# A change to a kernel

A Trainium2 kernel in raw Bass. Each change is traced through the code before it is run; then its result is given, and at the end why.

## The inputs

From the reference program:

~~~python
kernel_name = 'mk_perceiver_d4_seqx_r8_7ef273'
~~~

The reference program's inputs, by name, type and shape:

~~~text
x: float32 [64, 32, 128]
ctx_1024: float32 [64, 257, 128]
L0_xattn_W1: float32 [128, 128]
L0_xattn_b1: float32 [128]
L0_xattn_W2: float32 [128, 128]
L0_xattn_b2: float32 [128]
L0_xattn_gamma: float32 [128]
L0_xattn_beta: float32 [128]
L0_attn_A_log: float32 [128, 16]
L0_attn_D_param: float32 [128]
L0_attn_W_delta: float32 [128, 128]
L0_attn_b_delta: float32 [128]
L0_attn_W_B: float32 [128, 16]
L0_attn_W_C: float32 [128, 16]
L0_attn_W_router: float32 [128, 4]
L0_attn_Wg: float32 [4, 128, 256]
L0_attn_Wu: float32 [4, 128, 256]
L0_attn_Wd: float32 [4, 256, 128]
L0_attn_wn_exp: float32 [4, 256]
L0_attn_norm_w: float32 [128]
L0_ffn_router_w: float32 [128, 4]
L0_ffn_router_b: float32 [4]
L0_ffn_wq: float32 [4, 128, 128]
L0_ffn_bq: float32 [4, 128]
L0_ffn_wk: float32 [4, 128, 128]
L0_ffn_bk: float32 [4, 128]
L0_ffn_wv: float32 [4, 128, 128]
L0_ffn_bv: float32 [4, 128]
L0_ffn_wo: float32 [4, 128, 128]
L0_ffn_bo: float32 [4, 128]
L1_xattn_edge_index: int32 [2, 16]
L1_xattn_Wq: float32 [128, 128]
L1_xattn_bq: float32 [128]
L1_xattn_Wk: float32 [128, 128]
L1_xattn_bk: float32 [128]
L1_xattn_Wv: float32 [128, 128]
L1_xattn_bv: float32 [128]
L1_attn_w_q: float32 [128, 128]
L1_attn_w_k: float32 [128, 128]
L1_attn_w_v: float32 [128, 128]
L1_attn_w_o: float32 [128, 128]
L1_ffn_w12: float32 [8, 256, 128]
L1_ffn_w3: float32 [8, 128, 128]
L1_ffn_shared_w1: float32 [512, 128]
L1_ffn_shared_w2: float32 [512, 128]
L1_ffn_shared_w3: float32 [128, 512]
L1_ffn_router_w: float32 [8, 128]
L1_ffn_expert_bias: float32 [8]
L2_xattn_hW: float32 [128, 128]
L2_xattn_hb: float32 [128]
L2_xattn_cW: float32 [128, 128]
L2_xattn_cb: float32 [128]
L2_xattn_qW: float32 [128, 128]
L2_xattn_qb: float32 [128]
L2_xattn_kW: float32 [128, 128]
L2_xattn_kb: float32 [128]
L2_xattn_vW: float32 [128, 128]
L2_xattn_vb: float32 [128]
L2_xattn_oW: float32 [128, 128]
L2_xattn_ob: float32 [128]
L2_attn_wq: float32 [128, 128]
L2_attn_bq: float32 [128]
L2_attn_wk: float32 [128, 128]
L2_attn_bk: float32 [128]
L2_attn_wv: float32 [128, 128]
L2_attn_bv: float32 [128]
L2_attn_wo: float32 [128, 128]
L2_attn_bo: float32 [128]
L2_ffn_gate_w: float32 [16, 128]
L2_ffn_w1: float32 [16, 128, 512]
L2_ffn_w2: float32 [16, 512, 128]
L3_xattn_ln1_g: float32 [128]
L3_xattn_ln1_b: float32 [128]
L3_xattn_ln2_g: float32 [128]
L3_xattn_ln2_b: float32 [128]
L3_xattn_Wq: float32 [128, 1024]
L3_xattn_Wkv: float32 [128, 2048]
L3_xattn_Wo: float32 [1024, 128]
L3_attn_w_qkvw: float32 [128, 512]
L3_attn_w_out: float32 [128, 128]
L3_ffn_ln1_g: float32 [128]
L3_ffn_ln1_b: float32 [128]
L3_ffn_ln2_g: float32 [128]
L3_ffn_ln2_b: float32 [128]
L3_ffn_Wq: float32 [128, 128]
L3_ffn_Wk: float32 [128, 128]
L3_ffn_Wv: float32 [128, 128]
L3_ffn_Wo: float32 [128, 128]
L3_ffn_Wg: float32 [128, 8]
L3_ffn_W1: float32 [8, 128, 512]
L3_ffn_b1: float32 [8, 512]
L3_ffn_W2: float32 [8, 512, 128]
L3_ffn_b2: float32 [8, 128]
~~~

## The kernel

This version passes the check below. Parts that the changes do not touch are left out, as marked.

~~~python
from contextlib import ExitStack
import numpy as np
import concourse.bass as bass
from concourse import mybir
F32 = mybir.dt.float32
BF16 = mybir.dt.bfloat16
I32 = mybir.dt.int32
ALU = mybir.AluOpType
ACT = mybir.ActivationFunctionType
AXX = mybir.AxisListType.X
P = 128
NB, S, D = 64, 32, 128
NTOK = NB * S
NT = NTOK // P
BT = P // S
# ... lines 16 to 19 left out
H, HD = 16, 8
HG = 4
NG = H // HG
# ... lines 23 to 56 left out
    layer, _, work = name.partition("_")
# ... lines 58 to 61 left out
        self.tally, self.engine, self.count, self.seen, self.n = tally, engine, {}, {}, 0
    def done(self, name, key, by=1):
        t, sem = self.tally, f"{self.engine}_{work_of(name)}"
        self.count[sem] = self.count.get(sem, 0) + by
        assert not t.dry or (name, key) not in t.at, (name, key)
        t.at[name, key] = sem, self.count[sem]
        return t.sem(sem), by
    def step(self):
        self.n += 1
        return self.done(f"{self.engine}_step", self.n)
    def prev(self):
        return f"{self.engine}_step", self.n
    def due(self, *events):
        out = {}
        for event in events:
            if event is None:
                continue
            name, key = event
            if any(isinstance(k, int) and k < 0 for k in (key if isinstance(key, tuple) else (key,))):
                continue
            sem, value = ("any", 1) if self.tally.dry else self.tally.at[event]
            if value > max(self.seen.get(sem, 0), out.get(sem, 0)):
                out[sem] = value
        if self.tally.dry:
            return []
        self.seen.update(out)
        return [(self.tally.sem(sem), value) for sem, value in out.items()]
# ... lines 89 to 91 left out
    def take(self, *shape, parts=P):
        n = int(np.prod(shape))
        lo = self.at
        self.at += n
        assert self.at <= self.hi, ("region full", self.at, self.hi)
        ap = self.arena[0:parts, lo:lo + n]
        if len(shape) == 2:
            ap = ap.rearrange("p (a b) -> p a b", a=shape[0])
        if len(shape) == 3:
            ap = ap.rearrange("p (a b c) -> p a b c", a=shape[0], b=shape[1])
        return ap
# ... lines 103 to 126 left out
    return sum(w for _, w in pack)
# ... lines 128 to 133 left out
def spread(ap, shape, *axes):
    for ax in axes:
        ap = ap.unsqueeze(ax)
    return ap.broadcast_to(shape)
# ... lines 138 to 149 left out
        self.PS = stack.enter_context(nc.psum_tensor("PS", [P, 8, 512], F32))
# ... lines 151 to 155 left out
        self.C = columns(CONST_PACK, self.const_words)
# ... lines 157 to 175 left out
def norm_stats_dve(e, T, tag, q, src, eps, small, ready=None, twice=False, by_act=False, key=None):
# ... lines 177 to 197 left out
    e.reciprocal(s1, s0).then_inc(*T.step())
# ... lines 199 to 204 left out
def norm_apply_dve(e, T, tag, q, dst, src, small, gamma=None, beta=None, twice=False, key=None):
# ... lines 206 to 228 left out
def norm_dve(e, T, tag, dst, src, eps, small, ready=None, gamma=None, beta=None, twice=False):
# ... lines 230 to 241 left out
def norm_pool(e, T, g, tag, small, twice=False, qs=range(NQ)):
# ... lines 243 to 246 left out
    norm_pool(e, T, g, tag, small, qs=(q,))
# ... lines 248 to 266 left out
    for _ in range(n):
# ... lines 268 to 272 left out
def cols_pe(e, T, g, tag, src, free, banks, ready=None, warm=(0, 0, 0, 0), qs=range(NQ)):
# ... lines 274 to 283 left out
        free[b] = cols(tag, q)
# ... lines 285 to 291 left out
def cols_act(e, T, g, tag, dst, banks, by_position=False, qs=range(0, NQ, 2)):
    for q in qs:
# ... lines 294 to 296 left out
        e.copy(o, i).then_inc(*T.done("cols_act", (tag, q)))
def cols_dve(e, T, g, tag, dst, banks, by_position=False, qs=range(1, NQ, 2)):
# ... lines 299 to 303 left out
def lin_pe(e, T, g, tag, w_, src, free, banks, ready, qs=range(NQ)):
# ... lines 305 to 310 left out
        free[b] = lin(tag, q)
def lin_act(e, T, g, tag, dst, banks, bias=None, qs=range(0, NQ, 2)):
    n = dst.shape[0]
    for q in qs:
# ... lines 315 to 317 left out
        if bias is None:
            e.copy(o, i).then_inc(*T.done("lin_act", (tag, q)))
        else:
            e.activation(o, i, ACT.Identity, bias=bias).then_inc(*T.done("lin_act", (tag, q)))
def lin_dve(e, T, g, tag, dst, banks, bias=None, qs=range(1, NQ, 2)):
# ... lines 323 to 339 left out
    free[b] = after
# ... lines 341 to 347 left out
    free[b] = ("shift", tag)
# ... lines 349 to 352 left out
def soft_dve(e, T, tag, x, n, small):
# ... lines 354 to 363 left out
    e.reciprocal(small, small).then_inc(*T.step())
# ... lines 365 to 406 left out
def rows_to_x_dve(e, T, g, tag, b, q, bias=None, tmp=None):
# ... lines 408 to 428 left out
        norm_pool(e, T, self.g, self.n, self.g.small, qs=(q,))
    def start_dve(self, e, T, by_position=False):
# ... lines 431 to 437 left out
    def start_pe(self, e, T, free, fill=None):
# ... lines 439 to 443 left out
        cols_pe(e, T, g, self.n, g.XN, free, range(4), warm=warm, qs=range(NQ - 1))
        if fill is not None:
            fill()
        cols_pe(e, T, g, self.n, g.XN, free, range(4), warm=warm, qs=(NQ - 1,))
    def start_act(self, e, T, by_position=False):
# ... lines 449 to 458 left out
class CrossAttention:
# ... lines 460 to 465 left out
    def __init__(self, g, tag, room, qT, scale, O, slots, shift=None, unread=0, turned=False):
# ... lines 467 to 472 left out
        self.pT = [room.take(2 * P) for _ in range(2)]
# ... lines 474 to 500 left out
    def pe(self, e, T, free, ready, more, steps, idle, first=None):
        g, tag, PS = self.g, self.tag, self.g.PS
# ... lines 503 to 566 left out
    def act(self, e, T, more, steps, first=None):
        g, tag, PS = self.g, self.tag, self.g.PS
# ... lines 569 to 574 left out
        def keys_out(i):
            for w in T.due(("x_key_turn", (tag, i)), ("x_scores", (tag, i - 3))):
                e.wait_ge(*w)
            e.copy(self.kT[i % 3], PS[:, self.TURN_BANK, :]).then_inc(*T.done("x_kT_act", (tag, i)))
# ... lines 579 to 584 left out
        for i in range(steps):
# ... lines 586 to 589 left out
            if i < NT:
                for w in T.due(("x_turned", (tag, i)), ("x_sum", (tag, i - 2))):
                    e.wait_ge(*w)
                e.copy(self.pT[i % 2], PS[:, 3, 0:2 * P]).then_inc(*T.done("x_pT", (tag, i)))
# ... lines 594 to 599 left out
    def dve(self, e, T, more, steps):
        tag, PS = self.tag, self.g.PS
# ... lines 602 to 617 left out
        def output(i):
# ... lines 619 to 621 left out
            e.reciprocal(st[:, 3:4], st[:, 2:3]).then_inc(*T.step())
# ... lines 623 to 644 left out
        room = g.room(0)
# ... lines 646 to 661 left out
        g, W, free = self.g, self.g.W, dict.fromkeys(range(8))
# ... lines 663 to 690 left out
        cols_act(e, T, g, 0, g.XT, self.COLS, qs=(0,))
# ... lines 692 to 774 left out
class L0Attn(Layer):
# ... lines 776 to 781 left out
        room = g.room(1)
# ... lines 783 to 785 left out
        self.rest = [room.take(QW) for _ in range(2)]
# ... lines 787 to 819 left out
        g, PS, SN, E, F = self.g, self.g.PS, self.SN, self.E, self.F
        W, free = g.W, dict.fromkeys(range(8))
# ... lines 822 to 912 left out
    def act(self, e, T):
        g, PS, SN, E = self.g, self.g.PS, self.SN, self.E
# ... lines 915 to 919 left out
        def prepare(q, k):
            c, r = cut(q), self.rest[q % 2]
            if k == 0:
                for w in T.due(("a0_bc", q)):
                    e.wait_ge(*w)
                e.copy(parts[0:96, c], PS[0:96, self.MB, :]).then_inc(*T.done("a0_high", q))
            if k == 2:
                for w in T.due(("a0_rest", q)):
                    e.wait_ge(*w)
                e.copy(parts[32:64, c], r[32:64]).then_inc(*T.step())
                e.copy(parts[64:96, c], r[64:96]).then_inc(*T.done("a0_middle", q))
# ... lines 931 to 934 left out
            if k == 4:
# ... lines 936 to 940 left out
                e.copy(parts[64:96, c], r[64:96]).then_inc(*T.done("a0_parts", q))
# ... lines 942 to 956 left out
        for i in range(self.STEPS):
# ... lines 958 to 969 left out
            if q is not None:
                for w in T.due(("a0_yturned", q)):
                    e.wait_ge(*w)
                e.copy(quarter(self.acc, q), four(PS[:, self.DB, :])).then_inc(*T.done("a0_acc", q))
# ... lines 974 to 1039 left out
    def dve(self, e, T):
        g, PS, SN, E, F = self.g, self.g.PS, self.SN, self.E, self.F
# ... lines 1042 to 1045 left out
        def prepare(q, k):
            c, r = cut(q), self.rest[q % 2]
# ... lines 1048 to 1074 left out
        def route(q, part):
# ... lines 1076 to 1091 left out
            e.reciprocal(soft, soft).then_inc(*T.step())
# ... lines 1093 to 1121 left out
            e.reciprocal(soft, soft).then_inc(*T.step())
# ... lines 1123 to 1128 left out
        for i in range(self.STEPS):
# ... lines 1130 to 1177 left out
            if n is not None:
                q, x = self.place(n)
                rows = slice(4 * q, 4 * q + 4)
# ... lines 1181 to 1202 left out
class HeadAttention:
    def __init__(self, g, tag, room, qT, kT, ready, xT, wv, scale, OT, *, key_mask=None, block=None, softcap=None,
                 bias_col=None, bias_row=None, repeated=None, keepall=False):
        self.g, self.tag, self.qT, self.kT, self.ready, self.xT = g, tag, qT, kT, ready, xT
        self.wv, self.scale, self.OT, self.key_mask, self.block = wv, scale, OT, key_mask, block
        self.softcap, self.bias_col, self.bias_row, self.repeated = softcap, bias_col, bias_row, repeated
        self.keepall = keepall
        self.kB = [room.take(BT * HG * S) for _ in range(3)]
        if repeated is None:
            self.xR = [room.take(BT * HG * S) for _ in range(3)]
        self.pr = [room.take(H, S) for _ in range(NT if keepall else 3)]
        self.pT = [room.take(NG * P) for _ in range(2)]
        self.vB = [room.take(BT * D) for _ in range(3)]
        self.mx, self.sm = room.take(NT, H), room.take(NT, H)
        self.rest = room
    def output(self, q):
        return "h_out", (self.tag, 4 * q + 3)
    def score_bank(self, i):
        return NG * (i % 2) if self.keepall else 0
    def tile(self, i):
        return self.repeated[i] if self.repeated is not None else self.xR[i % 3]
    def pe_scores(self, e, T, free, i):
        g, PS, at0 = self.g, self.g.PS, self.score_bank(i)
        for w in T.due(*free_of(free, at0), ("h_keys", (self.tag, i)), *self.ready(i // 4)):
            e.wait_ge(*w)
        for n in range(NG):
            r = slice(S * n, S * n + S)
# ... lines 1230 to 1233 left out
        for n in range(NG if self.key_mask is not None else 0):
            k = e.matmul(PS[:, at0 + n, 0:P], self.block, spread(self.key_mask(i), [P, HG, S], 1), start=False, stop=True)
        k.then_inc(*T.done("h_scores", (self.tag, i)))
        free[at0] = ("h_less" if self.softcap is None else "h_tanh"), (self.tag, i)
        for n in range(1, NG):
            free[at0 + n] = free[at0]
    def pe_values(self, e, T, free, i):
        PS, b, x = self.g.PS, 4 + i % 2, self.tile(i)
# ... lines 1242 to 1246 left out
        free[b] = ("h_biased" if self.bias_row is not None else "h_masked"), (self.tag, i)
    def pe_turn(self, e, T, free, i):
        PS, p = self.g.PS, self.pr[i % len(self.pr)].rearrange("p (g h) k -> p g (h k)", g=NG)
        for w in T.due(free[6], ("h_normal", (self.tag, i))):
            e.wait_ge(*w)
        for n in range(NG):
            k = e.transpose(PS[:, 6, P * n:P * n + P], p[:, n, :], self.g.C["ident"])
        k.then_inc(*T.done("h_turned", (self.tag, i)))
        free[6] = ("h_pT", (self.tag, i))
    def pe_average(self, e, T, free, i):
        PS = self.g.PS
        for w in T.due(free[7], ("h_pT", (self.tag, i)), ("h_masked", (self.tag, i))):
            e.wait_ge(*w)
        for j in range(BT):
            for n in range(NG):
                k = e.matmul(PS[S * n:S * n + S, 7, S * j:S * j + S], self.vB[i % 3][:, D * j + S * n:D * j + S * n + S],
                             self.pT[i % 2][:, P * n + S * j:P * n + S * j + S], start=True, stop=True)
        k.then_inc(*T.done("h_average", (self.tag, i)))
        free[7] = ("h_out", (self.tag, i))
    def pe(self, e, T, free, fill=None):
# ... lines 1267 to 1276 left out
    def dve_less(self, e, T, i):
        g, tag, at0 = self.g, self.tag, self.score_bank(i)
        sc = g.PS[:, at0:at0 + NG, 0:P].rearrange("p g (h k) -> p g h k", h=HG)
        p = self.pr[i % len(self.pr)]
        if self.softcap is None:
            m4 = self.mx[:, i, :].rearrange("p (g h) -> p g h", g=NG)
# ... lines 1283 to 1287 left out
            e.tensor_tensor(p.rearrange("p (g h) k -> p g h k", g=NG), sc, spread(m4, [P, NG, HG, S], 3),
                            ALU.subtract).then_inc(*T.done("h_less", (tag, i)))
        else:
            for w in T.due(("h_tanh", (tag, i))):
                e.wait_ge(*w)
            e.scalar_tensor_tensor(out=p, in0=p, scalar=self.softcap, in1=spread(g.C["causal"], [P, H, S], 1),
# ... lines 1294 to 1299 left out
            e.tensor_tensor(p, p, spread(self.mx[:, i, :], [P, H, S], 2), ALU.subtract).then_inc(*T.done("h_less", (tag, i)))
    def dve_values(self, e, T, i):
        tag = self.tag
        v = self.vB[i % 3].rearrange("p (g h d) -> p g h d", h=HG, d=HD)
        own = spread(spread(self.g.C["rowmask"], [P, BT * NG, HG], 1), [P, BT * NG, HG, HD], 3)
# ... lines 1305 to 1307 left out
        if self.bias_row is None:
            e.tensor_tensor(v, src.rearrange("p (g h d) -> p g h d", h=HG, d=HD), own,
                            ALU.mult).then_inc(*T.done("h_masked", (tag, i)))
        else:
            e.tensor_tensor(four(self.vB[i % 3]), four(src), spread(self.bias_row, [P, BT, D], 1),
# ... lines 1313 to 1316 left out
    def dve(self, e, T, fill=None):
        tag = self.tag
        for i in range(NT + 2):
            if 0 <= i - 1 < NT:
# ... lines 1321 to 1326 left out
                e.reciprocal(sm, sm).then_inc(*T.done("h_total", (tag, i - 1)))
# ... lines 1328 to 1332 left out
    def act_repeat(self, e, T, i):
        d4 = self.tile(i).rearrange("p (b h k) -> p b h k", b=BT, h=HG)
# ... lines 1335 to 1338 left out
        e.copy(d4, spread(x3, [P, BT, HG, S], 2)).then_inc(
            *T.done("h_repeated", (self.tag if self.repeated is None else "shared", i)))
    def act_exp(self, e, T, i):
        tag, p = self.tag, self.pr[i % len(self.pr)]
        if self.softcap is not None:
            sc = self.g.PS[:, 0:NG, 0:P].rearrange("p g (h k) -> p g h k", h=HG)
            for n in range(NG):
                for w in T.due(("h_scores", (tag, i)), ("h_turned", (tag, i - 3))):
                    e.wait_ge(*w)
                k = e.activation(p.rearrange("p (g h) k -> p g h k", g=NG)[:, n], sc[:, n], ACT.Tanh,
                                 scale=self.scale / self.softcap)
# ... lines 1350 to 1352 left out
        if self.softcap is None:
# ... lines 1354 to 1356 left out
    def act_turned(self, e, T, i):
        for w in T.due(("h_turned", (self.tag, i)), ("h_average", (self.tag, i - 2))):
            e.wait_ge(*w)
        e.copy(self.pT[i % 2], self.g.PS[:, 6, :]).then_inc(*T.done("h_pT", (self.tag, i)))
    def act_out(self, e, T, i):
        o, ps = self.OT[:, P * i:P * i + P], self.g.PS[:, 7, 0:P]
        for w in T.due(("h_average", (self.tag, i))):
            e.wait_ge(*w)
        if self.bias_col is None:
            e.copy(o, ps).then_inc(*T.done("h_out", (self.tag, i)))
        else:
            e.activation(o, ps, ACT.Identity, bias=self.bias_col).then_inc(*T.done("h_out", (self.tag, i)))
    def act(self, e, T, fill=None):
# ... lines 1370 to 1383 left out
    def pool_keys(self, e, T, i):
        src = self.kT[:, P * i:P * i + P].rearrange("p (b k) -> p b k", b=BT)
        dst = self.kB[i % 3].rearrange("p (b h k) -> p b h k", b=BT, h=HG)
        for w in T.due(*self.ready(i // 4), ("h_scores", (self.tag, i - 3))):
            e.wait_ge(*w)
        for b in range(BT):
            k = e.tensor_tensor(dst[:, b], spread(src[:, b, :], [P, HG, S], 1), spread(self.g.C["headmask"], [P, HG, S], 2),
                                ALU.mult)
        k.then_inc(*T.done("h_keys", (self.tag, i)))
    def pool_normal(self, e, T, i, ready):
        p = self.pr[i % len(self.pr)]
        for w in T.due(ready):
            e.wait_ge(*w)
        e.tensor_tensor(p, p, spread(self.sm[:, i, :], [P, H, S], 2), ALU.mult).then_inc(*T.done("h_normal", (self.tag, i)))
    def pool_start(self, e, T):
        self.pool_keys(e, T, 0)
        self.pool_keys(e, T, 1)
    def pool(self, e, T):
        for i in range(NT + 2):
            if 0 <= i - 1 < NT:
                self.pool_normal(e, T, i - 1, ("h_total", (self.tag, i - 1)))
# ... lines 1405 to 1411 stand in the diff
        self.N = len(parts) * NT
# ... lines 1413 to 1421 stand in the diff
        return "h_out", (self.tag, NT * x + 4 * q + 3)
    def done(self, m):
        x, i = divmod(m - 6, NT)
        return (x, i // 4) if i % 4 == 0 and 0 <= x < len(self.parts) else None
    def pe(self, e, T, free, more):
        g, tag, PS = self.g, self.tag, self.g.PS
        def scores(m):
            (qT, kT, ready, keys, wv, mask), i = self.part(m)
            for w in T.due(*free_of(free, 0), ("h_keys", (tag, m)), *ready(i // 4)):
                e.wait_ge(*w)
            for n in range(NG):
                r = slice(S * n, S * n + S)
# ... lines 1434 to 1437 left out
            for n in range(NG if mask is not None else 0):
                k = e.matmul(PS[:, n, 0:P], self.block, spread(mask(i), [P, HG, S], 1), start=False, stop=True)
            k.then_inc(*T.done("h_scores", (tag, m)))
            for n in range(NG):
                free[n] = ("h_less" if self.softcap is None else "h_tanh"), (tag, m)
        def values(m):
            wv, i = self.parts[m // NT][4].rearrange("p (n h d) -> p h n d", n=NG, h=HG), m % NT
            for w in T.due(free[4]):
                e.wait_ge(*w)
            for j in range(BT):
                for h in range(HG):
                    k = e.matmul(PS[S * h:S * h + S, 4, S * j:S * j + S].rearrange("p (n d) -> p n d", n=NG),
                                 self.xT[:, P * i + S * j:P * i + S * j + S], wv[:, h], start=True, stop=True)
            k.then_inc(*T.done("h_values", (tag, m)))
            free[4] = ("h_masked", (tag, m))
        def turn(m):
            p = self.pr[m % 3].rearrange("p (g h) k -> p g (h k)", g=NG)
            for w in T.due(free[6], ("h_exp", (tag, m))):
                e.wait_ge(*w)
            for n in range(NG):
                k = e.transpose(PS[:, 6, P * n:P * n + P], p[:, n, :], g.C["ident"])
# ... lines 1459 to 1479 stand in the diff
            if m >= self.N:
                idle_pe(e, T, g, free, 0, 1)
            more(m)
            if 0 <= m - 2 < self.N:
                average(m - 2)
    def dve(self, e, T, more):
        g, tag, PS = self.g, self.tag, self.g.PS
        def less(m):
            sc = PS[:, 0:NG, 0:P].rearrange("p g (h k) -> p g h k", h=HG)
            m4 = self.mx[m % 3].rearrange("p (g h) -> p g h", g=NG)
            for w in T.due(("h_scores", (tag, m))):
                e.wait_ge(*w)
            e.tensor_reduce(m4, sc, AXX, ALU.max).then_inc(*T.step())
            for w in T.due(T.prev(), ("h_turned", (tag, m - 3))):
                e.wait_ge(*w)
# ... lines 1495 to 1507 stand in the diff
                e.wait_ge(*w)
            e.tensor_tensor(self.pT[m % 2].rearrange("p (a q) -> p a q", q=S), PS[:, 6, :].rearrange("p (a q) -> p a q", q=S),
                            spread(g.C["causal"], wide, 1), ALU.mult).then_inc(*T.done("h_pT", (tag, m)))
        for m in range(self.N + 3):
            if m < self.N and self.softcap is None:
                less(m)
            if 0 <= m - 1 < self.N and self.softcap is not None:
                turned(m - 1)
            if 0 <= m - 2 < self.N:
                divide(m - 2)
            more(m)
# ... lines 1519 to 1532 stand in the diff
                    for w in T.due(("h_scores", (tag, m)), ("h_turned", (tag, m - 3))):
                        e.wait_ge(*w)
# ... lines 1535 to 1544 stand in the diff
                e.copy(self.pT[(m - 1) % 2], PS[:, 6, :]).then_inc(*T.done("h_pT", (tag, m - 1)))
            more(m)
    def pool(self, e, T, more, first=None, then=None):
        tag = self.tag
        def keys(m):
            (qT, kT, queries, ready, wv, mask), i = self.part(m)
            src = kT[:, P * i:P * i + P].rearrange("p (b k) -> p b k", b=BT)
            dst = self.kB[m % 3].rearrange("p (b h k) -> p b h k", b=BT, h=HG)
            for w in T.due(*ready(i // 4), ("h_scores", (tag, m - 3))):
                e.wait_ge(*w)
            for b in range(BT):
                k = e.tensor_tensor(dst[:, b], spread(src[:, b, :], [P, HG, S], 1), spread(self.g.C["headmask"], [P, HG, S], 2),
# ... lines 1557 to 1563 stand in the diff
        keys(0)
        keys(1)
        if then is not None:
            then()
        for m in range(self.N + 3):
            if m + 2 < self.N:
                keys(m + 2)
            more(m)
class L0Ffn(Layer):
    n, E, unread = 2, 4, 8
    def __init__(self, g):
        self.g = g
        E, W = self.E, g.W
        room = g.room(2)
        self.qT, self.OT = [g.XN.rearrange("p t d -> p (t d)"), room.take(NTOK)], room.take(NTOK)
# ... lines 1579 to 1586 left out
        self.heads = HeadStream(g, "f0", late, [
            (self.qT[x % 2], self.kT[x % 2], lambda q, x=x: [self.made(0, x, q), ("f0_mask", x)],
             lambda q, x=x: [self.made(1, x, q)], W["f0_wv"][:, self.of(x)], lambda i, x=x: self.diag[x][:, i, :]) for x in range(E)], g.XT, 0.5, self.OT, self.block)
        self.room = Region(g.arena, room.at, room.hi)
    def of(self, x):
        return slice(D * x, D * x + D)
# ... lines 1593 to 1604 left out
    def pe(self, e, T):
        g, W, E, free = self.g, self.g.W, self.E, dict.fromkeys(range(8))
# ... lines 1607 to 1611 left out
        def project(x, k, q, banks):
            name, dst, w_, b_ = self.projection(k, x)
            lin_pe(e, T, g, (name, x), w_, g.XT, free, banks, lambda q: [cols(2, q)], qs=(q,))
# ... lines 1615 to 1618 left out
        b = self.heads.BANK
# ... lines 1620 to 1624 left out
        free[b] = ("f0_bias", 0)
        def more(m):
# ... lines 1627 to 1629 left out
            if self.heads.done(m) is not None:
                x, q = self.heads.done(m)
                rows_pe(e, T, g, ("f0_o", x), self.OT, W["f0_wo"][:, self.of(x)], q, b, free, [self.heads.output(x, q)],
                        ("f0_biased", 4 * x + q))
        self.heads.pe(e, T, free, more)
    def act(self, e, T):
        g = self.g
        self.start_act(e, T)
        def project(x, k, q, banks):
            name, dst, w_, b_ = self.projection(k, x)
# ... lines 1640 to 1644 left out
        def more(m):
            if self.piece(m) is not None:
                project(*self.piece(m), (self.heads.BANK,))
# ... lines 1648 to 1666 left out
    def dve(self, e, T):
# ... lines 1668 to 1675 left out
        def project(x, k, q, banks):
            name, dst, w_, b_ = self.projection(k, x)
# ... lines 1678 to 1695 left out
        def more(m):
            if m == 0:
                for w in T.due(("f0_bias_out", 0)):
                    e.wait_ge(*w)
                e.tensor_tensor(self.bias, four(g.PS[:, self.heads.BANK, :]), W["f0_bo"].rearrange("p (x d) -> p x d", x=E),
# ... lines 1701 to 1703 left out
            if self.piece(m) is not None:
                project(*self.piece(m), (self.heads.BANK,))
            if self.heads.done(m) is not None:
# ... lines 1707 to 1710 left out
                e.tensor_tensor(self.tmp[o % 2], four(g.PS[:, self.heads.BANK, :]), spread(self.bias[:, x, :], [P, 4, D], 1),
# ... lines 1712 to 1730 left out
        room = g.room(3)
# ... lines 1732 to 1739 left out
        g, W, free = self.g, self.g.W, dict.fromkeys(range(8))
# ... lines 1741 to 1794 left out
        room = g.room(6)
# ... lines 1796 to 1804 left out
        g, W, free = self.g, self.g.W, dict.fromkeys(range(8))
# ... lines 1806 to 1814 left out
        free[7] = ("x2_kc", 0)
# ... lines 1816 to 1911 left out
        PS, b, hT, x = self.g.PS, self.bank(n), self.hT[n % 2], self.places[n][0]
# ... lines 1913 to 1919 left out
        free[b] = ("e_weighed", (self.tag, n))
# ... lines 1921 to 1935 left out
class L1Attn(Layer):
    n = 4
    KINDS = ("k", "q")
    def __init__(self, g):
        self.g = g
        room = g.room(4)
        self.dst = [room.take(NTOK), room.take(NTOK)]
        self.rows, self.ms = [room.take(NT, D) for _ in range(2)], [room.take(NT, H) for _ in range(2)]
        self.squares = [room.take(4 * H, HD) for _ in range(2)]
        self.OT = room.take(NTOK)
        self.heads = HeadStream(g, 4, room, [(self.dst[1], self.dst[0], lambda q: [cols("a1_q", q)], lambda q: [cols("a1_k", q)],
                                              g.W["a1_wvT"], None)], g.XT, float(1.0 / np.sqrt(np.float32(HD))), self.OT,
                                softcap=50.0)
# ... lines 1949 to 1958 left out
    def pe(self, e, T):
        g, W, free = self.g, self.g.W, dict.fromkeys(range(8))
# ... lines 1961 to 1968 left out
        def more(m):
            b = self.heads.BANK
# ... lines 1971 to 1976 left out
    def act(self, e, T):
        g = self.g
        self.start_act(e, T)
        for n in range(2 * NQ + 1):
            if n < 2 * NQ:
# ... lines 1982 to 1987 left out
                e.copy(quarter(self.rows[n % 2], q), four(ps)).then_inc(*T.done("a1_rows", n))
            if n:
# ... lines 1990 to 1992 left out
                e.activation(mq, mq, ACT.Sqrt, scale=1.0 / HD, bias=g.C["eps_root"]).then_inc(*T.done("a1_sqrt", n - 1))
# ... lines 1994 to 1999 left out
    def pool(self, e, T):
        def normal(pieces):
            for n in pieces:
# ... lines 2003 to 2005 left out
                e.tensor_tensor(r, r, spread(self.mean_squares(n), [P, 4 * H, HD], 2), ALU.mult).then_inc(*T.done("a1_normal", n))
# ... lines 2007 to 2011 left out
    def dve(self, e, T):
        g = self.g
        self.start_dve(e, T)
        for n in range(2 * NQ + 1):
# ... lines 2016 to 2020 left out
            if n:
# ... lines 2022 to 2024 left out
                e.reciprocal(mq, mq).then_inc(*T.done("a1_root", n - 1))
# ... lines 2026 to 2037 left out
class L1Ffn(Layer):
# ... lines 2039 to 2042 left out
        room = g.room(5)
        self.sc, self.sel, self.work = room.take(NT, E), room.take(NT, E), room.take(NT, E)
        self.room = Region(g.arena, room.at, room.hi)
# ... lines 2046 to 2061 left out
    def pe(self, e, T):
        g, W, free = self.g, self.g.W, dict.fromkeys(range(8))
# ... lines 2064 to 2069 left out
        before = None
        for part, n, at in self.order:
            x, q = part.places[n]
            for f in range(part.n_hidden):
                k = at + f
                b = 2 * (k % 3)
                for b, w_, name, after in zip((b, b + 1), self.weights(x, f), ("f1_gate", "f1_up"), ("f1_silu", "f1_hidden")):
                    for w in T.due(free[b], cols(5, q)):
                        e.wait_ge(*w)
                    e.matmul(g.PS[:, b, :], w_, g.XT[:, cut(q)], start=True, stop=True).then_inc(*T.done(name, k))
# ... lines 2080 to 2087 left out
    def act(self, e, T):
        g = self.g
        self.start_act(e, T)
        for q in (0, 2):
            for w in T.due(("rows_out", ("f1_r", q))):
                e.wait_ge(*w)
            e.copy(quarter(self.sc, q), four(g.PS[:, 4 + q, 0:4 * self.E])).then_inc(*T.done("f1_logit_act", q))
# ... lines 2095 to 2113 left out
    def dve(self, e, T):
# ... lines 2115 to 2125 left out
        e.reciprocal(sc, sc).then_inc(*T.step())
# ... lines 2127 to 2135 left out
        before = None
# ... lines 2137 to 2155 left out
class L2Attn(Layer):
# ... lines 2157 to 2161 left out
        room = g.room(7)
        self.qT, self.kT, self.OT = room.take(NTOK), room.take(NTOK), room.take(NTOK)
# ... lines 2164 to 2170 left out
        g, W, h, free = self.g, self.g.W, self.heads, dict.fromkeys(range(8))
# ... lines 2172 to 2178 left out
        for b, src, ready, name, after in ((0, h.mx.rearrange("p t h -> p (t h)"), ("h_less", (7, NT - 1)), "a2_best_turned", "a2_best"),
                                           (1, self.sel.rearrange("p a s -> p (a s)"), ("a2_sel", 0), "a2_sel_turned", "a2_chosen")):
# ... lines 2181 to 2218 left out
    def dve(self, e, T):
# ... lines 2220 to 2236 left out
        e.reciprocal(h.sm, h.sm).then_inc(*T.done("a2_sel", 0))
# ... lines 2238 to 2245 left out
class L2Ffn(Layer):
# ... lines 2247 to 2254 left out
        room = g.room(8)
        room.hi -= L3Cross.EARLY
        self.back, self.slot, self.gate = room.take(NT, D), room.take(NT).bitcast(I32), room.take(NT)
# ... lines 2258 to 2262 left out
        self.room = Region(g.arena, room.at, room.hi)
# ... lines 2264 to 2266 left out
        self.before = [room.take(NT, E), room.take(NT, E)]
# ... lines 2268 to 2301 left out
        g, W, E, CAP, HC, free = self.g, self.g.W, self.E, self.CAP, self.HC, dict.fromkeys(range(8))
# ... lines 2303 to 2310 left out
        free[0] = ("f2_place", 0)
# ... lines 2312 to 2341 left out
        self.after.free = free
    def act(self, e, T):
        g, E = self.g, self.E
        self.start_act(e, T)
        for q in (0, 2):
            for w in T.due(("rows_out", ("f2_r", q))):
                e.wait_ge(*w)
            e.copy(quarter(self.probs, q), four(g.PS[:, 4 + q, 0:4 * E])).then_inc(*T.done("f2_logit_act", q))
        soft_act(e, T, 8, self.probs)
        self.after.act_products(e, T)
        for a in (0, 2, 4):
            for w in T.due(("f2_turned", a)):
                e.wait_ge(*w)
            e.copy(self.sT[:, 512 * a:512 * a + 512], g.PS[:, 1 + a, :]).then_inc(*T.done("f2_sT_act", a))
# ... lines 2356 to 2361 left out
    def pool(self, e, T):
        g, t = self.g, self.g.t
        self.start_pool(e, T)
        e.memset(self.back, 0.0).then_inc(*T.done("f2_cleared", 0))
# ... lines 2366 to 2405 left out
        before, other = self.before
# ... lines 2407 to 2461 left out
class L3Cross(Layer):
# ... lines 2463 to 2468 left out
        room = Region(g.arena, g.MID_LO, g.MID_HI)
# ... lines 2470 to 2476 left out
        room = Region(g.arena, ARENA - self.EARLY, ARENA)
# ... lines 2478 to 2480 left out
        room = Region(g.arena, g.MID_HI + self.SKIP, ARENA - self.EARLY)
# ... lines 2482 to 2484 left out
        self.pT = [room.take(2, NH * S) for _ in range(3)]
# ... lines 2486 to 2564 left out
        W, PS = self.g.W, self.g.PS
# ... lines 2566 to 2575 left out
    def act_products(self, e, T):
        for n in range(8):
# ... lines 2578 to 2582 left out
            else:
                e.copy(o, ps).then_inc(*T.done("x3_folded", n))
# ... lines 2585 to 2645 left out
    def key_var_early(self, e, T, i):
        mean, var, less = self.key_mean(e, T, i)
        e.tensor_scalar(less, mean, -1.0, None, ALU.mult).then_inc(*T.step())
        e.tensor_scalar(var, var, 1e-5, None, ALU.add).then_inc(*T.done("k3_var", i))
    def key_var(self, e, T, i):
        mean, var, less = self.key_mean(e, T, i)
        e.tensor_tensor(less, self.own("minus").broadcast_to([P, BT * 2]), mean, ALU.mult).then_inc(*T.step())
# ... lines 2653 to 2669 left out
    def pe(self, e, T):
        g, W, PS, NH, NS, UL, free = self.g, self.g.W, self.g.PS, self.NH, self.NS, self.UL, self.free
        for w in T.due(free[6], ("x3_last", 0)):
            e.wait_ge(*w)
        e.transpose(PS[:, 6, 0:NB], self.last, g.C["ident"][0:NB, 0:NB]).then_inc(*T.done("x3_last_turned", 0))
        free[6] = ("x3_lastT", 0)
# ... lines 2676 to 2775 left out
    def act(self, e, T):
        g, PS, NS, UL = self.g, self.g.PS, self.NS, self.UL
# ... lines 2778 to 2785 left out
        def queries(i, k, b):
# ... lines 2787 to 2789 left out
            e.copy(o, ps).then_inc(*T.done("k3_query_act", (i, k)))
# ... lines 2791 to 2812 left out
        for n in range(NB + BT - 1):
# ... lines 2814 to 2816 left out
            if n < NB:
                for w in T.due(("k3_wturned", (n, 0)), ("k3_chunks", n - 3)):
                    e.wait_ge(*w)
                e.copy(self.pT[n % 3][:, 0, :], PS[:, 4, :]).then_inc(*T.done("k3_pT_act", n))
            if n + 1 < NB:
                exps(n + 1, (2, 3))
            if n >= 3 and n % 2 and n - 2 < NB:
                for m in (n - 3, n - 2):
# ... lines 2825 to 2827 left out
                    e.copy(o, ps).then_inc(*T.done("k3_oT_act", m))
# ... lines 2829 to 2832 left out
            if n < NB and n % 2:
# ... lines 2834 to 2836 left out
                e.copy(self.p3[m % 2], PS[:, 4, :]).then_inc(*T.done("k3_p3", m))
# ... lines 2838 to 2868 left out
    def dve(self, e, T):
        g, W, PS, NS, UL, UP = self.g, self.g.W, self.g.PS, self.NS, self.UL, self.UP
# ... lines 2871 to 2908 left out
        def normal(n):
            st = self.st[:, n % 2]
            for k in (0, 2):
# ... lines 2912 to 2914 left out
                e.reciprocal(over, st[:, 4 + k:6 + k]).then_inc(*T.step())
# ... lines 2916 to 2925 left out
        for n in range(NB + BT - 1):
            i, j = divmod(n, BT)
            if n < NB:
# ... lines 2929 to 2933 left out
                e.tensor_copy(self.pT[n % 3][:, 1, :], PS[:, 5, :]).then_inc(*T.done("k3_pT_dve", n))
# ... lines 2935 to 2955 left out
class L3Attn(Layer):
# ... lines 2957 to 2960 left out
    PASSES_AT = {0: (("first", 0), ("second", 0)), 1: (("sums", 0), ("first", 1)), 2: (("second", 1), ("sums", 1)),
# ... lines 2962 to 2969 left out
    def __init__(self, g):
        self.g = g
        NP, NU = self.NP, self.NU
# ... lines 2973 to 2982 left out
        room = Region(g.arena, g.MID_LO, L3Cross.last_words(g))
        self.pa, self.pb = [[room.take(self.JE, n2)] for _ in range(2)]
        self.pa.append(room.take(self.JE, n2))
        room = Region(g.arena, g.MID_HI + L3Cross.SKIP, g.spare.lo)
# ... lines 2987 to 2990 left out
        room = Region(g.arena, ARENA - L3Cross.EARLY, ARENA - L3Ffn.EARLY)
# ... lines 2992 to 3028 left out
    def rest(self, table):
# ... lines 3030 to 3059 left out
    def turn_pe(self, e, T, free, t, b):
# ... lines 3061 to 3063 left out
        e.transpose(g.PS[:, b, 0:P], g.XN[:, t % 2, :], g.C["ident"]).then_inc(*T.done("m3_xturned", t))
        free[b] = ("m3_xT", t)
    def features_pe(self, e, T, free, q, k, b):
        g, w_ = self.g, self.g.W["a3_w"]
# ... lines 3068 to 3082 left out
    def pe(self, e, T):
# ... lines 3084 to 3107 left out
        def subtract(u):
            w_ = 2 * NP
# ... lines 3110 to 3142 left out
    def turned_act(self, e, T, t, b):
# ... lines 3144 to 3148 left out
        e.copy(o, self.g.PS[:, b, 0:P].rearrange("p (b h r) -> p b h r", b=nb, r=2)).then_inc(*T.done("m3_xT", t))
    def features_act(self, e, T, q, k, b):
        for w in T.due(("m3_z_out", (q, k)), ("m3_mixed", self.NU * (q - 2) + self.NU - 1)):
            e.wait_ge(*w)
        e.copy(self.z[q % 2][:, 4 * k:4 * k + 4, :], four(self.g.PS[:, b, :])).then_inc(*T.done("m3_z_act", (q, k)))
# ... lines 3154 to 3165 left out
    def act(self, e, T):
        g, PS = self.g, self.g.PS
        fence_before(e, T, self.n)
        def turned_back(q, b):
            for w in T.due(("m3_back_turned", q)):
                e.wait_ge(*w)
            e.copy(self.yT[q], PS[:, b, :]).then_inc(*T.done("m3_yT", q))
# ... lines 3173 to 3234 left out
    def pool(self, e, T):
        fence_before(e, T, self.n)
        features = [("m3_z_act", (self.LAST, 2)), ("m3_z_dve", (self.LAST, 3))]
        rest = [(what, self.unit(u)) for several in self.rest(self.PASSES_AT) for what, u in several]
# ... lines 3239 to 3281 left out
    def mix_dve(self, e, T, U, sums):
# ... lines 3283 to 3285 left out
        e.reciprocal(total, total).then_inc(*T.step())
# ... lines 3287 to 3308 left out
    def dve(self, e, T):
# ... lines 3310 to 3326 left out
        def weigh(u):
# ... lines 3328 to 3333 left out
            e.reciprocal(total, total).then_inc(*T.step())
# ... lines 3335 to 3385 left out
class L3Ffn(Layer):
# ... lines 3387 to 3489 left out
    def pe(self, e, T):
# ... lines 3491 to 3542 left out
        def turn(k):
# ... lines 3544 to 3546 left out
            e.transpose(g.PS[:, b, 0:P], self.x[k % self.SLOTS][:, 0:D], C["ident"]).then_inc(*T.done("f3_turned", k))
# ... lines 3548 to 3573 left out
    def act(self, e, T):
# ... lines 3575 to 3579 left out
        def turned(q):
# ... lines 3581 to 3583 left out
            e.copy(quarter(self.rows[1], q)[:, :, 0:D], quarter(self.rows[0], q)[:, :, 0:D]).then_inc(*T.done("f3_parts", q))
# ... lines 3585 to 3594 left out
        for q in range(NQ):
            for w in T.due(("f3_gates_turned", q)):
                e.wait_ge(*w)
            e.copy(self.wT[:, cut(q)], g.PS[0:self.E, 4 + q, :]).then_inc(*T.done("f3_wT", q))
# ... lines 3599 to 3648 left out
    def pick(self, e, T, q):
# ... lines 3650 to 3678 left out
        e.tensor_tensor(quarter(self.both, q), quarter(self.sel[0], q), quarter(self.sel[1], q), ALU.add).then_inc(*T.step())
        for j in range(4 * q, 4 * q + 4):
            for w in T.due(T.prev()):
                e.wait_ge(*w)
            e.tensor_tensor(self.run[:, j + 1, :], self.run[:, j, :], self.both[:, j, :], ALU.add).then_inc(*T.step())
# ... lines 3684 to 3686 left out
    def spot(self, e, T, q):
# ... lines 3688 to 3708 left out
        e.reciprocal(g1, self.den).then_inc(*T.step())
# ... lines 3710 to 3748 left out
    def dve(self, e, T):
# ... lines 3750 to 3764 left out
        def more(m):
            if self.heads.done(m) is not None:
# ... lines 3767 to 3770 left out
                e.tensor_tensor(x, four(g.PS[:, self.heads.BANK, :]), x, ALU.add).then_inc(*T.done("f3_second", q))
# ... lines 3772 to 3809 left out
        for q in range(NQ):
            x = quarter(g.X, q)
            for c in range(self.K):
                for w in T.due((f"f3_back{q}", (q, 1)), T.prev()):
                    e.wait_ge(*w)
                e.tensor_tensor(x, x, quarter(self.back[c], q), ALU.add).then_inc(*(T.done("f3_final", q) if c else T.step()))
# ... lines 3816 to 4001 left out
~~~

## The check

Each version is built for the chip and then run in the instruction-level simulator with its race detector on. The run must end, and the outputs must be finite and agree with the reference within bounds. A version can fail by a data race, a semaphore race, a deadlock, NaN or inf, wrong values, a read of memory that it has not written, or a refusal by the build. The simulator fills memory that was never written with NaN and refuses most reads of bytes that still belong to an earlier tile.

## Change 1, to the kernel above

~~~diff
--- before.py
+++ after.py
@@ -1405,7 +1405,7 @@
             if i + 2 < NT:
                 self.pool_keys(e, T, i + 2)
 class HeadStream:
-    BANK = 5
+    BANK, WIDE = 5, S + HG
     def __init__(self, g, tag, room, parts, xT, scale, OT, block=None, softcap=None):
         self.g, self.tag, self.parts, self.xT, self.scale, self.OT, self.block = g, tag, parts, xT, scale, OT, block
         self.softcap = softcap
@@ -1413,9 +1413,10 @@
         self.kB = [room.take(BT * HG * S) for _ in range(3)]
         self.pr = [room.take(H, S) for _ in range(3)]
         self.pT = [room.take(NG * P) for _ in range(2)]
-        self.vB = [room.take(BT * D) for _ in range(3)]
+        self.vB = [room.take(BT * NG * self.WIDE) for _ in range(3)]
         self.mx = [room.take(H) for _ in range(3)]
-        self.rest = [room.take(P) for _ in range(2)]
+        self.rest = [room.take(H) for _ in range(2)]
+        self.mean = [room.take(P) for _ in range(2)]
     def part(self, m):
         return self.parts[m // NT], m % NT
     def output(self, x, q):
@@ -1459,21 +1460,26 @@
             k.then_inc(*T.done("h_turned", (tag, m)))
             free[6] = ("h_pT", (tag, m))
         def average(m):
-            v, p = self.vB[m % 3], self.pT[m % 2]
+            v, p, w_ = self.vB[m % 3], self.pT[m % 2], self.WIDE
             for w in T.due(free[7], ("h_pT", (tag, m)), ("h_masked", (tag, m)), ("h_cleared", tag)):
                 e.wait_ge(*w)
             for j in range(BT):
                 for n in range(NG):
-                    r = slice(S * n, S * n + S)
-                    k = e.matmul(PS[r, 7, S * j:S * j + S], v[:, D * j + S * n:D * j + S * n + S],
-                                 p[:, P * n + S * j:P * n + S * j + S], start=True, stop=True)
-            for n in range(NG):
-                k = e.matmul(PS[S * n:S * n + S, 7, P:2 * P], g.C["headsum"], p[:, P * n:P * n + P], start=True, stop=True)
+                    a = NG * j + n
+                    k = e.matmul(PS[S * j:S * j + S, 7, w_ * n:w_ * n + w_], p[:, P * n + S * j:P * n + S * j + S],
+                                 v[:, w_ * a:w_ * a + w_], start=True, stop=True)
             k.then_inc(*T.done("h_average", (tag, m)))
-            free[7] = ("h_out", (tag, m))
+            free[7] = ("h_mean", (tag, m))
+        def back(m):
+            for w in T.due(("h_mean", (tag, m)), ("h_out", (tag, m - 1))):
+                e.wait_ge(*w)
+            e.transpose(PS[:, 7, 2 * P:3 * P], self.mean[m % 2], g.C["ident"]).then_inc(*T.done("h_back", (tag, m)))
         for m in range(self.N + 3):
             if m < self.N:
                 scores(m)
+            if 0 <= m - 3 < self.N:
+                back(m - 3)
+            if m < self.N:
                 values(m)
             if 0 <= m - 1 < self.N:
                 turn(m - 1)
@@ -1495,13 +1501,16 @@
             e.tensor_tensor(self.pr[m % 3].rearrange("p (g h) k -> p g h k", g=NG), sc, spread(m4, [P, NG, HG, S], 3),
                             ALU.subtract).then_inc(*T.done("h_less", (tag, m)))
         def divide(m):
-            rest, i = self.rest[m % 2], m % NT
+            rest, both = self.rest[m % 2], PS[:, 7, 0:NG * self.WIDE].rearrange("p (n w) -> p n w", n=NG)
             for w in T.due(("h_average", (tag, m))):
                 e.wait_ge(*w)
-            e.reciprocal(rest, PS[:, 7, P:2 * P]).then_inc(*T.step())
-            for w in T.due(T.prev()):
-                e.wait_ge(*w)
-            e.tensor_tensor(self.OT[:, P * i:P * i + P], PS[:, 7, 0:P], rest, ALU.mult).then_inc(*T.done("h_out", (tag, m)))
+            e.reciprocal(rest.rearrange("p (n h) -> p n h", n=NG), both[:, :, S:]).then_inc(*T.step())
+            for w in T.due(T.prev(), ("h_back", (tag, m - 2))):
+                e.wait_ge(*w)
+            e.tensor_tensor(self.mean[m % 2].rearrange("p (n h d) -> p n h d", n=NG, h=HG),
+                            both[:, :, 0:S].rearrange("p n (h d) -> p n h d", h=HG),
+                            spread(rest.rearrange("p (n h) -> p n h", n=NG), [P, NG, HG, HD], 3),
+                            ALU.mult).then_inc(*T.done("h_mean", (tag, m)))
         def turned(m):
             wide = [P, NG * BT, S]
             for w in T.due(("h_turned", (tag, m)), ("h_average", (tag, m - 2))):
@@ -1519,14 +1528,21 @@
     def act(self, e, T, more):
         tag, PS = self.tag, self.g.PS
         def values(m):
-            v = self.vB[m % 3].rearrange("p (a h d) -> p a h d", h=HG, d=HD)
+            v = self.vB[m % 3].rearrange("p (a w) -> p a w", w=self.WIDE)[:, :, 0:S].rearrange("p a (h d) -> p a h d", h=HG)
             for w in T.due(("h_values", (tag, m)), ("h_average", (tag, m - 3)), ("h_cleared", tag)):
                 e.wait_ge(*w)
             for h in range(HG):
                 r = slice(S * h, S * h + S)
                 k = e.copy(v[r, :, h, :], PS[r, 4, 0:P].rearrange("p (a d) -> p a d", d=HD))
             k.then_inc(*T.done("h_masked", (tag, m)))
+        def out(m):
+            i = m % NT
+            for w in T.due(("h_back", (tag, m))):
+                e.wait_ge(*w)
+            e.copy(self.OT[:, P * i:P * i + P], PS[:, 7, 2 * P:3 * P]).then_inc(*T.done("h_out", (tag, m)))
         for m in range(self.N + 3):
+            if m >= 3 and self.softcap is None:
+                out(m - 3)
             if m < self.N:
                 p, scale, before = self.pr[m % 3], self.scale, "h_less"
                 if self.softcap is not None:
@@ -1535,10 +1551,14 @@
                     e.activation(p.rearrange("p (g h) k -> p g (h k)", g=NG), PS[:, 0:NG, 0:P], ACT.Tanh,
                                  scale=self.scale / self.softcap).then_inc(*T.done("h_tanh", (tag, m)))
                     scale, before = self.softcap, "h_tanh"
+                    if m >= 3:
+                        out(m - 3)
                 values(m)
                 for w in T.due((before, (tag, m))):
                     e.wait_ge(*w)
                 e.activation(p, p, ACT.Exp, scale=scale).then_inc(*T.done("h_exp", (tag, m)))
+            elif self.softcap is not None:
+                out(m - 3)
             if 0 <= m - 1 < self.N and self.softcap is None:
                 for w in T.due(("h_turned", (tag, m - 1)), ("h_average", (tag, m - 3))):
                     e.wait_ge(*w)
@@ -1557,7 +1577,9 @@
                                     ALU.mult)
             k.then_inc(*T.done("h_keys", (tag, m)))
         for v in self.vB:
-            k = e.memset(v, 0.0)
+            v = v.rearrange("p (a w) -> p a w", w=self.WIDE)
+            e.memset(v[:, :, 0:S], 0.0)
+            k = e.tensor_copy(v[:, :, S:], spread(self.g.C["rowmask"], [P, BT * NG, HG], 1))
         k.then_inc(*T.done("h_cleared", tag))
         if first is not None:
             first()
~~~

### Trace

1. Hunks in order.
- `WIDE = S + HG` = 36. `BANK` stays 5.
- `vB` grows from 512 to `BT*NG*36` = 576 words (3 slots), `rest` shrinks from 128 to 16, and `mean` is new (2 × 128).
- PE `average`: operands swapped, output at `PS[S*j:.., 7, 36n:36n+36]`, `headsum` matmuls removed, `free[7]` becomes `h_mean`. New `back(m)` transposes `mean` into bank 7, columns 256:384, event `h_back`.
- DVE `divide`: reads bank 7 columns 0:144, writes `rest` and `mean`, signals `h_mean`, no longer writes `OT`.
- ACT: `values` writes a strided `vB` view. New `out(m)` copies bank 7 columns 256:384 to `OT` and signals `h_out`.
- Pool: memset of `v[:, :, 0:S]` and a copy of `rowmask` into `v[:, :, S:]`, then `h_cleared`.

2. Shapes and legality. In `average`, lhsT is `p[:, 128n+32j : +32]`, [128, 32], and rhs is `v[:, 36a : 36a+36]`, [128, 36]. The output is [32, 36] at partitions 0/32/64/96. The last trip j=3, n=3 has a=15: `v` columns 540:576 and PSUM columns 108:144, both in range. Each matmul has `start=True, stop=True`, so no accumulation group is left open. `divide` takes one PSUM tensor input per instruction, and Pool touches SBUF only. The transpose moves a [128,128] `mean` of arena words into fp32 PSUM. SBUF growth is 3×64 − 2×112 + 2×128 = 224 words per partition; the region totals are left out.

3. Values. Rows of `pT` are (h, key) for group n, and columns are tokens. ACT `values` puts head h's values on partitions 32h:32h+32 in `v[r, :, h, :]`, and the rest of the first 32 columns is zero from the memset. The output row is then token (j, q), columns (h, d) for group n, and the 4 extra columns are sums of `p` weighted by `rowmask`. `dve_values` broadcasts `rowmask` as [P, ., HG] onto the same layout, which fits a per-head row selector, although its contents are left out. `mean` is (n h d) per token, and the transpose yields features by tokens, the old `OT` layout. Who writes the sum columns before the first read? Pool, and `average` waits on `("h_cleared", tag)`, which is attached to the last copy. Memset and copy write disjoint columns. The arithmetic is consistent.

4. Program order per step m.
PE: `scores(m)`, `back(m-3)`, `values(m)`, `turn(m-1)`, `more(m)`, `average(m-2)`.
DVE: `less(m)` or `turned(m-1)`, then `divide(m-2)`, then `more(m)`.
ACT without softcap: `out(m-3)`, `values(m)`, exp(m), the `pT` copy for m−1. With softcap: tanh(m), `out(m-3)`, `values(m)`, exp(m). In the tail, m = N..N+2 runs `out(N-3)` to `out(N-1)`, so every tile is written once.

5. Deadlock? `back(m-3)` needs `h_mean(m-3)` from DVE step m−1, which needs `average(m-3)` from PE step m−1, and `h_out(m-4)` from ACT step m−1, which needs `back(m-4)` from PE step m−1. `divide(k)` needs `h_back(k-2)` from PE step k+1, ahead of `average(k)` at step k+2. `heads.done(m)` for m=10 gives q=1 and waits for `h_out` of tile 7 in PE's `more(10)`. ACT issues `out(7)` in step 10 (first without softcap, right after tanh(10) with it), after `back(7)` earlier in PE step 10. The waits point backwards, so no cycle appears in the printed lines.

6. Bank 7 now has four users: PE writes 0:144 (`average`), DVE reads 0:144 (`divide`), PE writes 256:384 (`back`), ACT reads 256:384 (`out`). The Trainium skill, "PSUM — Partial Sum Buffer", states that two engines on one bank × quadrant at once collide whether or not the columns overlap, and that guarding goes by bank, not by address. All four users span 128 partitions. Pairs:
- `average(k)` against `divide(k)`: closed by `("h_average", (tag, m))`.
- `average(k)` against `divide(k-1)`: closed by `free[7] = ("h_mean", ...)`.
- `back(k)` against `divide(k)`: closed by `("h_mean", (tag, m))`.
- `back(k)` against `divide(k+1)`: that divide waits for `average(k+1)`, issued after `back(k)` in step k+3. The same page says matmuls start and complete in program order, so this is ordered.
- `back(k)` against `out(k-1)` and `out(k)`: closed by `h_out(m-1)` and `h_back(m)`.

7. Remaining pair: `out(k)` on ACT against `average(k+1)` on PE. Does `average(k+1)` wait for `h_out(k)`? It names only `free[7]` = `h_mean(k)`, `h_pT(k+1)`, `h_masked(k+1)` and `h_cleared`. A transitive order may exist.
Without softcap (L0Ffn), k=0: ACT step 3 runs `out(0)`, `values(3)`, exp(3), then the copy giving `h_pT(2)`. `average(1)` at PE step 3 waits for `h_pT(1)` and `h_masked(1)`, from ACT steps 2 and 1, both before `out(0)`. PE's other waits in step 3 after `back(0)`: `values(3)` waits for `free[4]` = `h_masked(2)` (ACT step 2), and `turn(2)` waits for `h_pT(1)` and `h_exp(2)` (ACT step 2). None follows `out(0)`. `more(3)` may add a wait on bank 5 or `h_out`. The lines of `piece` are left out, and `free[5]` names an earlier piece's evacuation. At m=10, `rows_pe` waits for `h_out(7)`, which closes that trip, but `done(m)` fires only every fourth step. So on trips such as m=3, ACT's read of bank 7 and PE's write of bank 7 are unordered in the printed lines.

8. With softcap (L1Attn), k=0: `h_pT` comes from DVE, and ACT runs `out(0)` in step 3 after tanh(3). `average(1)` waits for `h_masked(1)` and for `h_pT(1)` from DVE step 2, and `turn(2)` waits for `h_exp(2)`. Again nothing names an ACT event at or after `out(0)`. `done(m)` is first set at m=6, so it cannot cover m=3. The last trip has no `average(N)`, so `out(N-1)` is free of this pair.

9. A second pair follows: `divide(k+1)` on DVE reads bank 7 after `average(k+1)` with no order to `out(k)`. That page counts ScalarE and VectorE reads of one bank as colliding too.

10. SBUF reuse. `mean[m%2]` is protected by `h_back(m-2)`. `rest[m%2]` is DVE-only: the wait on `average(m)` follows `h_mean(m-1)`, which comes after the read in `divide(m-2)`. `OT` overwrite for expert x+1, tile i: `out` follows `back`, which PE issues after the `rows_pe` matmuls of expert x that read those columns. For tiles 12–15, `rows_pe` is at m=18+16x and the rewrite of tile 12 is at m=31+16x. These are ordered.

11. Weighing. Shapes, values and wait cycles close. The accesses are ordered byte by byte, but the missing order between `out(k)` and `average(k+1)` on bank 7 exists on every schedule, first in L0Ffn at step 3. The doubt is whether left-out `more` lines close it, or whether the detector judges only overlapping bytes. The forecast is a PSUM bank conflict reported as a data race.

Verdict before the run: it fails with a data race (chance of passing: 17 in 100).

### Result

The version failed with a data race.

~~~text
PsumBankConflict: PSUM bank conflict (core 0): PE WRITE(PS) and the earlier Activation READ(PS) both use PSUM bank 7, partitions 0-31, and nothing orders them: the earlier instruction is Activation instruction #378 and engine PE is only synchronized with Activation instructions through #377.
Prior Instruction I-21730 : ACT TensorCopy wait:S[s_pe_back]>=1 out=[dt.float32@arena_set+23249:[[53200, 128], [1, 128]]] in=[dt.float32@PS_set+3840:[[4096, 128], [1, 128]]]  update:S[s_act_out]++1
Current Instruction I-1644 :  PE Matmult out=[dt.float32@PS_set+3584:[[4096, 32], [1, 36]]] in=[dt.float32@arena_set+11872:[[53200, 128], [1, 36]], dt.float32@arena_set+10784:[[53200, 128], [1, 32]]] start_tensor_calc=True stop_tensor_calc=True tile_size=(128, 32) tile_position=(0, 0) 
  Fi
~~~

## Trying a fix

Step 7 found this: `PS_set+3840` is column 256 of bank 7, read by `out`; the PE write at `PS_set+3584` is `average`, column 0. `back` leaves `free[7]` at `h_mean`. Recording `h_out` there covers the next `average` and anything using bank 7 after the stream.

~~~diff
--- before.py
+++ after.py
@@ -1475,4 +1475,5 @@
                 e.wait_ge(*w)
             e.transpose(PS[:, 7, 2 * P:3 * P], self.mean[m % 2], g.C["ident"]).then_inc(*T.done("h_back", (tag, m)))
+            free[7] = ("h_out", (tag, m))
         for m in range(self.N + 3):
             if m < self.N:
~~~

`back(k)` precedes `average(k+1)` in the same PE step, so the latter now waits for `h_out(k)`. `divide(k+1)` inherits that order through `h_average`, and `h_mean(k)` stays covered because `back(k)` waited for it. ACT can issue `out(k)` before anything that needs `average(k+1)`, so no cycle appears. No space is added. A fault in the left-out layer code or a value error hidden by the first stop remains possible, but less likely. Chance of passing: 84 in 100.

The patched version passed the check.

The run confirms that the reported pair is ordered and that no second fault stops the check; the patched version was not run on a chip. The patch cures the fault. It gives up the overlap of `out(k)` with `average(k+1)`, which the bank rule forbids. That something uses bank 7 after the stream through `free[7]` rests on left-out lines, and no run tested that part alone.

## Why change 1 failed

The Trainium skill, "PSUM — Partial Sum Buffer", has PSUM guarded by bank × quadrant, not by address. Before the change `free[7]` named `h_out`, which `divide` signalled as the bank's only reader, so each `average` followed the last read.

By that page a chip is harmed whenever the two accesses overlap in time: status 1004 and mostly wrong read data (not run).

The trace in hindsight. Step 7 decided it by listing the waits of `average(1)` and finding none at or after `out(0)`; step 6 supplied the bank rule.

The result settles both doubts of step 11: the left-out `more` lines do not order the pair reported, and the detector judges by bank, since columns 0:36 and 256:384 are disjoint.

The pair in step 9 (`divide(k+1)` against `out(k)`) is not in the message. The patched version orders it too, because `divide(k+1)` waits for `h_average(k+1)`, which now follows `h_out(k)`.

Step 3 rested on the unseen contents of `rowmask`, step 7 on `piece`, and steps 5, 7 and 10 on the body of `rows_pe`.

To carry over. When a change adds a region or an engine to the users of a PSUM bank, list every writer and reader of that bank × quadrant and order each cross-engine pair, whatever the columns. The next matmul into that bank × quadrant must be ordered after every earlier access by another engine there, through one event, several events or a chain of waits.
